# A change to a kernel

A Trainium2 kernel in raw Bass. Each change is traced through the code before it is run; then its result is given, and at the end why.

## The inputs

From the reference program:

~~~python
kernel_name = 'mk_seq_postln_d1_jaxref_r8_d1e1ea'
~~~

The reference program's inputs, by name, type and shape:

~~~text
L0_attn_x: float32 [2, 1024, 256]
L0_attn_wq_w: float32 [256, 256]
L0_attn_wq_b: float32 [256]
L0_attn_wk_w: float32 [64, 256]
L0_attn_wk_b: float32 [64]
L0_attn_wv_w: float32 [64, 256]
L0_attn_wv_b: float32 [64]
L0_attn_cp_w: float32 [256, 256]
L0_attn_cp_b: float32 [256]
L0_ffn_gate_w: float32 [16, 256]
L0_ffn_gate_b: float32 [16]
L0_ffn_w1_shared: float32 [256, 176]
L0_ffn_w2_shared: float32 [176, 256]
L0_ffn_w3_shared: float32 [256, 176]
L0_ffn_w1_routed: float32 [16, 256, 176]
L0_ffn_w2_routed: float32 [16, 176, 256]
L0_ffn_w3_routed: float32 [16, 256, 176]
~~~

## The kernel

This version passes the check below. Parts that the changes do not touch are left out, as marked.

~~~python
from contextlib import ExitStack
import concourse.bass as bass
import numpy as np
from concourse import mybir
F32 = mybir.dt.float32
F32R = mybir.dt.float32r
BF16 = mybir.dt.bfloat16
U16 = mybir.dt.uint16
U32 = mybir.dt.uint32
ALU = mybir.AluOpType
ACT = mybir.ActivationFunctionType
AX_X = mybir.AxisListType.X
P = 128
B, T, C = 2, 1024, 256
NH, G = 16, 4
NKV = NH // G
HD = C // NH
KVW = NKV * HD
KC = C // P
TT = T // P
HALF = 512
NHALF = T // HALF
TH = HALF // P
NE, HID, TOPK = 16, 176, 4
# ... lines 25 to 31 left out
GROUPS = B * T // HALF
PROBROWS = 3 * NE
PAIRS = ((0, 0), (0, 1), (0, 2), (1, 0), (1, 1), (2, 0))
ROWS = len(PAIRS) * HD
MROWS = 2
QROWS = ROWS + MROWS
NSLOT = 3
# ... lines 39 to 45 stand in the diff
REG = B * T + P
META = 3 * TOPK
ROW = C + META
NTILE = 2 * -(-(B * T * TOPK // P + NE) // 2)
NRP = NTILE // 2
NSHP = NT // 2
# ... lines 52 to 54 left out
FAR = B * T * TOPK
NXS, NYS, NSEL, AHEAD = 3, 2, 6, 3
NSCAT = 8
HEADGROUPS = [(b, q, g) for b in range(B) for q in range(NHALF) for g in range(NKV)]
NK = len(HEADGROUPS)
def max_units(q):
    if q:
        return [(i, (h,), c, HALF, c0) for i in range(TH, TT) for h in range(G) for c0, c in ((0, HALF), (HALF, (i + 1) * P - HALF))]
    units = [(0, (0, 1, 2, 3), P, P, 0)] + [(1, (h, h + 1), 2 * P, 2 * P, 0) for h in (0, 2)]
    units += [(i, (h,), (i + 1) * P, HALF, 0) for i in (2, 3) for h in range(G)]
    return units
# ... lines 66 to 75 stand in the diff
def rows_items(b, q):
    items = []
    for s in range(TH + 3):
        for lag, name in ((0, "yT"), (1, "cp"), (2, "ln"), (3, "x1T")):
            if 0 <= s - lag < TH:
                items.append((name, b, q * TH + s - lag))
    items += [("gate", b, q), ("route", b, q), ("rank", b, q)]
    return items + ([("list", 0)] if (b, q) == (B - 1, NHALF - 2) else [])
S_KINDS = ("proj", "v", "smax", "mrow", "norm", "cp", "gate", "rank", "list")
T_KINDS = ("wT", "xT", "st", "yT", "x1T")
STEPS = [(k, n) for k, (_, q, _) in enumerate(HEADGROUPS) for n in range(len(exp_steps(q)))]
# ... lines 87 to 90 left out
def span(kind, item):
    if kind == "xT":
        return 0.44, 0.48, 0
    if kind == "proj":
# ... lines 95 to 97 left out
    if kind == "smax":
        q = HEADGROUPS[item[1]][1]
        i, heads, n, _, c0 = max_units(q)[item[2]]
        extra = 0.7 if item[2] == len(max_units(q)) - 1 else 0
        return len(heads) * (n / 2400 + (0.062 if c0 + n == (i + 1) * P else 0.009)), 0, (len(heads) * n + 65) / 960 + extra
    if kind == "mrow":
        return 0.15, 0, 0.3
    if kind in ("st", "pv"):
        n = HALF - exp_steps(HEADGROUPS[item[1]][1])[item[2]][1]
# ... lines 107 to 113 stand in the diff
    return ("st", k, len(exp_steps(HEADGROUPS[k][1])) - 1, G - 1)
def weight_units():
    after = {("wA", 0, 3): [("evac", 0)]}
    units = [("wA", 3 * c, min(3 * c + 3, NX)) for c in range(6)]
    units += [("wB", 3 * c, min(3 * c + 3, NX)) for c in range(6)]
    units += [("wU", e) for e in range(10)]
    projected = [("split", B - 1, m, half) for m in range(KC + 1) for half in range(NHALF)] + [("v", B - 1), ("wT", 3)]
    after[("wB", 0, 3)] = projected
    after[("wU", 1)] = [("kload", B - 1, half) for half in range(NHALF)]
    after[("wU", 2)] = [("pv", NK // B - 1, len(exp_steps(1)) - 1)]
    after[("wU", 5)] = [("qload", s) for s in range(NK // 2)]
    after[("wU", 7)] = [("pv", 11, len(exp_steps(HEADGROUPS[11][1])) - 1)]
    after[("wU", 9)] = [("pv", 13, len(exp_steps(HEADGROUPS[13][1])) - 1)]
    return [(u, after.get(u, [])) for u in units]
# ... lines 128 to 134 stand in the diff
        need = []
        if kind == "proj":
            _, b, m, half = item
            need = [("xT", b, KC - 1, half), ("wT", 1)]
            if b:
                need += [("kload", b - 1, half), ("qload", 2 * half), ("qload", 2 * half + 1)]
        elif kind == "v":
            need = [("xT", item[1], KC - 1, NHALF - 1), ("wT", 2)]
        elif kind == "xT" and item[1]:
            need = [("v", item[1] - 1), ("proj", item[1] - 1, KC, 1)]
        elif kind == "split":
            need = [("proj",) + item[1:]]
        elif kind == "kload":
            need = [("split", item[1], 0, item[2])]
            if item[1:] == (0, 0):
                need.append(("split", 0, 1, 0))
        elif kind == "qload":
            s = item[1]
            b, q, g = HEADGROUPS[2 * s]
            need = [("split", b, 1 + g // 2, q)]
            if s >= NSLOT:
                last = 2 * (s - NSLOT) + 1
                need.append(("st", last, len(exp_steps(HEADGROUPS[last][1])) - 1, G - 1))
# ... lines 158 to 163 stand in the diff
                need.append(("mrow", item[1] - 1))
        elif kind == "st":
            _, k, n, h = item
            need = [("mrow", k)]
            step = STEP_NO[(k, n)]
            if step >= NPROB:
                need.append(("pv",) + STEPS[step - NPROB])
        elif kind == "pv":
            _, k, n = item
            need = [("st", k, n, G - 1), ("v", HEADGROUPS[k][0])]
            if n == 0 and k:
                need.append(("evac", k - 1))
        elif kind == "evac":
            need = [("pv", item[1], len(exp_steps(HEADGROUPS[item[1]][1])) - 1)]
            if item[1] >= 2:
                need.append(("norm", item[1] - 2))
        elif kind == "norm":
            need = [("evac", item[1])]
            b, q, _ = HEADGROUPS[item[1]]
            if b:
                need.append(("yT", b - 1, q * TH + TH - 1))
        elif kind == "yT":
            _, b, i = item
            need = [("norm", (b * NHALF + i // TH) * NKV + NKV - 1)]
        elif kind == "cp":
            need = [("yT",) + item[1:], ("wT", 3)]
        elif kind == "ln":
            need = [("cp",) + item[1:]]
        elif kind == "x1T":
            need = [("ln",) + item[1:]]
        elif kind == "gate":
            need = [("x1T", item[1], item[2] * TH + TH - 1)]
        elif kind == "route":
            need = [("gate",) + item[1:]]
        elif kind == "rank":
            need = [("route",) + item[1:]]
        elif kind == "list":
            need = [("rank", B - 1, NHALF - 2)]
# ... lines 202 to 223 left out
    def put(item):
# ... lines 225 to 239 left out
        if kind in ("split", "cp") or kind == "st" and item[3] == G - 1 and exp_steps(HEADGROUPS[item[1]][1])[item[2]][2]:
# ... lines 241 to 248 left out
        elif kind in ("kload", "qload"):
            clock["sp"] = end = t if item == ("qload", 0) else t + 0.65 * len(PAIRS)
            end += LAND
        elif kind == "mrow":
            clock["sp"] = max(clock["sp"], end) + 0.65
            end = clock["sp"] + LAND - 0.65
        elif kind in ("ln", "gate"):
            clock["sp"] = max(clock["sp"], end) + 0.65
        done[item] = end
        seq.append(item)
        if kind == "rank":
            scatters.extend((end, ("scat",) + item[1:] + (n,)) for n in range(TH * TOPK))
    def scatter():
        at_, item = scatters.pop(0)
        seq.append(item)
        clock["pool"] = max(clock["pool"], at_) + 1.05
    def behind(last):
        busy = clock["pe"]
        if background and (last or clock["sp"] <= busy and len(parts) < 3
                           and all(done.get(n, busy + 1.0) <= busy for n in background[0][1])):
            u = background.pop(0)[0]
            if u == ("wB", 0, 3):
                clock["pool"] = max(clock["pool"], clock["pe"]) + 3.7
                seq.append(("wzero",))
            clock["sp"] = max(clock["sp"], clock["pe"]) + (2.6 if u[0] == "wB" else 1.3)
            seq.append(("wload",) + u)
            parts.append((clock["sp"] + LAND_W, u))
        if lows and (last or lows[0][0] <= busy and clock["dve"] <= busy + 0.3):
            u = lows.pop(0)[1]
            clock["dve"] = max(clock["dve"], busy) + 1.43
            seq.append(("wlow",) + u)
        if parts and not (parts[0][1][0] == "wB" and lows) and (
                last or parts[0][0] <= busy and clock["act"] <= busy + 0.3
                and (parts[0][1][0] == "wB" or clock["pool"] <= busy)):
            u = parts.pop(0)[1]
            clock["act"] = max(clock["act"], busy) + (1.6 if u[0] == "wB" else 0.8)
            if u[0] == "wB":
                lows.append((clock["act"] + HOP, u))
            else:
                clock["pool"] = max(clock["pool"], clock["act"]) + 1.7
            seq.append(("wsplit",) + u)
        if scatters and (last or max(scatters[0][0], clock["pool"]) <= busy + 1.0):
            scatter()
    exps = [("st", k, n, h) for k, n in STEPS for h in range(G)]
    pvs = [("pv", k, n) for k, n in STEPS]
    loads = []
    for s in range(NK // 2):
        b, q, g = HEADGROUPS[2 * s]
        if g == 0:
            loads.append(("kload", b, q))
# ... lines 299 to 316 stand in the diff
        found = []
        for rank, stream in enumerate(streams):
            if at[rank] == len(stream):
                continue
            item = stream[at[rank]]
# ... lines 322 to 324 left out
            wait = max(0.0, t - clock["pe"])
            for engine, kinds in (("act", ("split", "evac")), ("dve", ("ln", "route"))):
                if item[0] in kinds:
                    wait = max(0.0, ready(item) - max(clock[engine], clock["pe"]))
            if stream is ahead and at[-1] < len(exps) and clock["dve"] - clock["pe"] > pace:
                wait = max(wait, 0.3)
            found.append((wait if wait > 0.05 else 0.0, rank))
        return sorted(found)
    def take(rank):
        item = streams[rank][at[rank]]
        at[rank] += 1
        put(item)
        for e, busy in enumerate(span(item[0], item)):
            left[e] -= busy
# ... lines 339 to 346 left out
        for item in seq[state[2]:]:
# ... lines 348 to 377 left out
def rows_steps():
    b, q = B - 1, NHALF - 1
    steps = []
    for s in range(TH + 3):
        steps.append([(name, b, q * TH + s - lag) for lag, name in ((0, "yT"), (1, "cp"), (2, "ln"), (3, "x1T"))
# ... lines 383 to 385 left out
SEQ = plan()
# ... lines 387 to 393 left out
S_NO, T_NO = count(*S_KINDS), count(*T_KINDS)
BEFORE_LATE = {"S": sum(i[0] in S_KINDS for i in SEQ), "T": sum(i[0] in T_KINDS for i in SEQ)}
PV_NO, EVAC_NO = count("pv"), count("evac")
PROJ_NO, CP_NO, LN_NO = count("proj"), count("cp"), count("ln")
SEL_NO = {item: n + 1 for n, item in enumerate(
    i for i in SEQ if i[0] == "st" and i[3] == G - 1 and exp_steps(HEADGROUPS[i[1]][1])[i[2]][2])}
# ... lines 400 to 406 stand in the diff
AORDER = [u for u in WORDER if u[0] != "wB"]
BORDER = [u for u in WORDER if u[0] == "wB"]
def attention_moe(nc, x, wq_w, wq_b, wk_w, wk_b, wv_w, wv_b, cp_w, cp_b, gate_w, gate_b,
                  w1_shared, w2_shared, w3_shared, w1_routed, w2_routed, w3_routed,
                  rot_q, rot_k, expert_of, iota_e, out):
    xs_dram = nc.dram_tensor("xs_scratch", (NX * REG, ROW), F32, kind="Internal").ap()
    y4_dram = nc.dram_tensor("y4_scratch", (FAR, C), F32, kind="Internal").ap()
    ctx = ExitStack()
    with ctx:
        def sem(name):
            return ctx.enter_context(nc.semaphore(name))
# ... lines 418 to 420 left out
        def sb(name, shape, dt=F32):
            width = 2 if dt is BF16 else 4
            size = -(-int(np.prod(shape[1:])) * width // 32) * 32
# ... lines 424 to 431 left out
        ones_b = sb("ones_b", [P, P], BF16)
# ... lines 433 to 437 left out
        gb_b = sb("gb_b", [P, NE])
        iota_b = sb("iota_b", [P, NE])
        regb = sb("regb", [P, NE])
        m128 = sb("m128", [P, NE])
        one16 = sb("one16", [P, NE])
        base = sb("base", [P, NE])
# ... lines 444 to 494 left out
        weights = place[0]
        wB = sb("wB", [P, NX, C], F32R)
# ... lines 497 to 509 left out
        wq_n = sb("wq_n", [P, KC, C])
        wk_n = sb("wk_n", [KVW, C])
# ... lines 512 to 514 left out
        rq = sb("rq", [P, KC, P])
        rk = sb("rk", [KVW, KVW])
        bq_n = sb("bq_n", [P, KC])
        bk_n = sb("bk_n", [KVW, 1])
# ... lines 519 to 524 left out
        xT = sb("xT", [P, KC, T])
        rest = sb("rest", [P, NREST, HALF])
        kp = sb("kp", [KVW, 3, T], BF16)
        KS = [sb("KS0", [QROWS, NKV, T], BF16)]
        V = [sb("V0", [P, TT, NKV, 2 * HD])]
# ... lines 530 to 534 left out
        KS.append(sb("KS1", [QROWS, NKV, T], BF16))
        V.append(sb("V1", [P, TT, NKV, 2 * HD]))
        y = [sb(f"y{i}", [P, TH, C]) for i in range(2)]
        O = sb("O", [P, 2, HALF])
        yT = sb("yT", [P, 2, KC, P])
# ... lines 540 to 551 left out
        psG = pb("psG", [P, 2, 2, P], F32, moe)
        psR2 = pb("psR2", [P, HALF], F32, moe)
        psY = pb("psY", [P, 2, HALF], F32, moe)
        moe.close()
        att = ExitStack()
        psS = pb("psS", [P, 4, HALF], F32, att)
# ... lines 558 to 569 stand in the diff
        s_T = sem("s_T")
        s_Tfree = sem("s_Tfree")
        s_part1 = sem("s_part1")
        s_part2 = sem("s_part2")
        s_part3 = sem("s_part3")
        s_kload = [[sem(f"s_kload{b}_{h}") for h in range(NHALF)] for b in range(B)]
# ... lines 576 to 646 left out
        def loads_of(u):
            return {"wA": 2 if u[1] == 0 else 1, "wB": 4 if u[1] == 0 else 2, "wU": 2}[u[0]]
        @block.sync
        def _(sp):
            def xload(b, half):
                t0 = b * T + half * HALF
# ... lines 653 to 670 stand in the diff
            def queries_part(s, part):
                b, q, g = HEADGROUPS[2 * s]
                m = g // 2
                sp.wait_ge((s_part1, s_part2, s_part3)[part], PROJ_NO[("proj", b, 1 + m, q)])
                for a, pair in enumerate(PAIRS):
                    if pair[0] == part:
                        sp.dma_start(QS[a * HD:(a + 1) * HD, QAT[s % NSLOT], :, :],
                                     qp[:, m, part, q * HALF:(q + 1) * HALF]).then_inc(s_qload[s % NSLOT], 16)
            def load_weights(u):
# ... lines 680 to 688 left out
                if u[0] == "wA":
                    parts = [(wA_raw[:, :, 1, :], slice(0, KA))]
                else:
                    parts = [(wB_raw[0:KB, :, :], slice(KA, HID)), (wB_raw[KB2:KB2 + KB, :, :], slice(KA, HID))]
                for to, rows in parts:
                    if lo == 0:
                        sp.dma_start(to[:, 0, :], w2_shared[rows, :]).then_inc(s, 16)
                    e0 = max(lo, 1)
                    sp.dma_start(to[:, e0:hi, :],
                                 w2_routed[e0 - 1:hi - 1, rows, :].rearrange("e h d -> h e d")).then_inc(s, 16)
            def freed(u):
                if u == ("wB", 0, 3):
                    sp.wait_ge(s_wzero, 1)
                    sp.wait_ge(s_part3, len(PROJ_NO))
                    sp.wait_ge(s_Sfree, max(S_NO[("v", B - 1)], S_NO[("proj", B - 1, KC, 1)]))
                    sp.wait_ge(s_Tfree, T_NO[("wT", 3)])
                elif u == ("wU", 1):
                    for half in range(NHALF):
                        sp.wait_ge(s_kload[B - 1][half], 16 * len(PAIRS))
                elif u == ("wU", 2):
                    sp.wait_ge(s_pv, PV_NO[("pv", NK // B - 1, len(exp_steps(1)) - 1)])
# ... lines 710 to 712 left out
                elif u in (("wU", 7), ("wU", 9)):
                    last = 11 if u[1] == 7 else 13
                    sp.wait_ge(s_pv, PV_NO[("pv", last, len(exp_steps(HEADGROUPS[last][1])) - 1)])
            def run(item):
# ... lines 717 to 723 left out
                elif kind == "qload":
                    s = item[1]
                    if s >= NSLOT:
                        last = 2 * (s - NSLOT) + 1
                        sp.wait_ge(s_T, T_NO[("st", last, len(exp_steps(HEADGROUPS[last][1])) - 1, G - 1)])
# ... lines 729 to 734 left out
                    if s == 3:
                        sp.wait_ge(s_const, CONSTS)
                        sp.dma_start(xs_dram[NE * REG:NE * REG + NE * P, :].rearrange("(m p) c -> p m c", p=P),
                                     padrow[:, :].unsqueeze(1).to_broadcast([P, NE, ROW])).then_inc(s_pad, 16)
# ... lines 739 to 755 left out
            def pads(e0):
                if e0 == 0:
                    sp.wait_ge(s_bi, 1)
                _, rows = nc.values_load_multi_w_load_instructions(
# ... lines 760 to 768 left out
            for n in range(NRP):
# ... lines 770 to 773 left out
                if n % 2 == 0:
                    _, rows = nc.values_load_multi_w_load_instructions(
# ... lines 776 to 780 left out
                for t in range(2):
                    sp.dma_start(xs[:, n % NXS, t, :], xs_dram[bass.ds(rows[2 * (n % 2) + t], P), :]).then_inc(s_xs[n % NXS], 16)
# ... lines 783 to 797 left out
        def _(pool):
            chain = [0]
            def link(ins):
                chain[0] += 1
                ins.then_inc(s_pool, 1)
                pool.wait_ge(s_pool, chain[0])
            for m in (ident, ident_b, mask_b, padrow):
                nc.gpsimd.memset(m[:, :], 0.0).then_inc(s_const, 1)
            for m in (tri_b, ones_b):
                nc.gpsimd.memset(m[:, :], 1.0).then_inc(s_const, 1)
            pool.wait_ge(s_const, 6)
            for m in (ident, ident_b):
                nc.gpsimd.affine_select(out=m[:, :], in_=m[:, :], compare_op=ALU.not_equal, fill=1.0, base=0,
                                        pattern=[[-1, P]], channel_multiplier=1).then_inc(s_const, 1)
            nc.gpsimd.affine_select(out=mask_b[:, :], in_=mask_b[:, :], compare_op=ALU.is_ge, fill=NEG, base=0,
                                    pattern=[[-1, P]], channel_multiplier=1).then_inc(s_const, 1)
            nc.gpsimd.affine_select(out=tri_b[:, :], in_=tri_b[:, :], compare_op=ALU.is_ge, fill=0.0, base=-1,
                                    pattern=[[1, P]], channel_multiplier=-1).then_inc(s_const, 1)
            nc.gpsimd.memset(eps_pow[:, :], -0.5).then_inc(s_const, 1)
            nc.gpsimd.memset(padrow[:, ID], -1.0).then_inc(s_const, 1)
            pool.dma_start(cp_n[:, :, :], cp_w.rearrange("(m p) c -> p m c", p=P)).then_inc(s_wload2, 16)
            pool.dma_start(cpb_b[:, :], cp_b.partition_broadcast(P)).then_inc(s_wload2, 16)
            pool.dma_start(gb_b[:, :], gate_b.partition_broadcast(P)).then_inc(s_wload2, 16)
            pool.dma_start(iota_b[:, :], iota_e.partition_broadcast(P)).then_inc(s_wload2, 16)
            nc.gpsimd.iota(x1row[:, :, DT], pattern=[[P * TOPK, NT], [1, TOPK]], base=-FAR, channel_multiplier=TOPK,
                           allow_small_or_imprecise_dtypes=True).then_inc(s_const, 1)
            nc.gpsimd.iota(jcol[:, :], pattern=[[0, 1]], base=0, channel_multiplier=1,
# ... lines 825 to 830 stand in the diff
                if n == 0:
                    pool.wait_ge(s_slot, h + 1)
                    pool.wait_ge(s_const, CONSTS)
                nc.gpsimd.indirect_dma_start(
                    xs_dram, bass.IndirectOffsetOnAxis(ap=slotu[:, h, i, k:k + 1], axis=0),
                    x1row[:, tile_of(b, q * TH + i), :], None, bounds_check=NX * REG - 1,
                    oob_is_err=False).then_inc(s_scat[h], 16)
            def run(item):
                kind = item[0]
                if kind == "split":
                    _, b, m, half = item
                    n = PROJ_NO[("proj", b, m, half)] - 1
                    rows = KVW if m == 0 else P
                    part = (kp if m == 0 else qp[:, m - 1, :, :])[:, :, half * HALF:(half + 1) * HALF]
                    pool.wait_ge(s_part2, n + 1)
                    nc.gpsimd.tensor_tensor(part[:, 2, :], rest[0:rows, n % NREST, :], part[:, 1, :], ALU.subtract).then_inc(s_part3, 1)
                elif kind == "norm":
                    b, i = divmod(item[1], NHALF * NKV)
                    if item[1] == 0:
                        pool.wait_ge(s_wload2, 16 * WLOADS2)
                    if i == 0:
                        pool.wait_ge(s_T, T_NO[("xT", b, KC - 1, NHALF - 1)])
                    row = x1[:, tile_of(b, i), :]
                    nc.gpsimd.tensor_tensor(row, row, cpb_b[:, :], ALU.add).then_inc(s_res, 1)
                elif item in SEL_NO:
                    _, k, n, _ = item
                    pool.wait_ge(s_Tfree, T_NO[item])
# ... lines 858 to 864 left out
                elif kind == "wzero":
                    pool.wait_ge(s_part3, len(PROJ_NO))
                    pool.wait_ge(s_Sfree, max(S_NO[("v", B - 1)], S_NO[("proj", B - 1, KC, 1)]))
# ... lines 868 to 883 left out
            def choose(n):
# ... lines 885 to 889 left out
                link(nc.gpsimd.tensor_tensor(prs[:, j, :, :, :], xs[:, n % NXS, :, C + TOPK:ROW].rearrange("p t (a k) -> p t a k", a=2),
                                             eqs[:, j, :, :].unsqueeze(2).to_broadcast([P, 2, 2, TOPK]), ALU.mult))
                for k in (2, 1):
                    link(nc.gpsimd.tensor_tensor(prs[:, j, :, :, 0:k], prs[:, j, :, :, 0:k], prs[:, j, :, :, k:2 * k], ALU.add))
                nc.gpsimd.tensor_scalar(dst[:, j, :], prs[:, j, :, 1, 0], float(FAR), None, ALU.add).then_inc(s_sel, 1)
# ... lines 895 to 901 left out
            for n in range(NSCAT):
                scatter_rows(B - 1, NHALF - 1, n)
            for n in range(AHEAD):
                choose(n)
            for n in range(NRP):
                if n + AHEAD < NRP:
                    choose(n + AHEAD)
                send(n)
                if NSCAT + n < TH * TOPK:
                    scatter_rows(B - 1, NHALF - 1, NSCAT + n)
            for n in range(NSHP):
                pool.wait_ge(s_var2, n + 1)
# ... lines 914 to 922 stand in the diff
                kind = item[0]
                if kind in T_KINDS:
                    ps = psR2 if item in LATE else psT[:, (T_NO[item] - 1) % 3, :]
                if kind == "st":
                    _, k, n, h = item
                    c0 = exp_steps(HEADGROUPS[k][1])[n][1]
# ... lines 929 to 931 left out
                    act.wait_ge(s_T, T_NO[item])
                    nc.scalar.activation(prob[:, step % NPROB, h, 0:HALF - c0], ps[:, 0:HALF - c0], ACT.Exp).then_inc(s_Tfree, 1)
                elif kind == "evac":
                    k = item[1]
                    if k >= 2:
                        act.wait_ge(s_S, S_NO[("norm", k - 2)])
                    act.wait_ge(s_pv, PV_NO[("pv", k, len(exp_steps(HEADGROUPS[k][1])) - 1)])
                    nc.scalar.copy(O[:, k % 2, :], psO[:, :]).then_inc(s_evac, 1)
                elif kind == "wT":
                    act.wait_ge(s_T, T_NO[item])
                    if item[1] == 0:
                        nc.scalar.copy(wqT[:, :, :], ps.rearrange("p (k o) -> p k o", k=KC)).then_inc(s_Tfree, 1)
                    elif item[1] == 1:
# ... lines 945 to 947 left out
                        nc.scalar.copy(bk[:, :], ps[0:KVW, o + KC:o + KC + 1]).then_inc(s_Tfree, 1)
                        act.wait_ge(s_Tfree, T_NO[item])
                    elif item[1] == 2:
                        o = KC * KVW
                        nc.scalar.copy(wvT[:, :, :], ps[:, 0:o].rearrange("p (k o) -> p k o", k=KC)).then_inc(s_bias, 1)
                        nc.scalar.copy(gwT[:, :, :], ps[:, o:o + KC * NE].rearrange("p (k o) -> p k o", k=KC)).then_inc(s_Tfree, 1)
                    else:
                        nc.scalar.copy(cpT[:, :, :], ps.rearrange("p (k o) -> p k o", k=KC)).then_inc(s_Tfree, 1)
                elif kind == "xT":
                    _, b, k, half = item
                    if b and (k, half) == (0, 0):
                        act.wait_ge(s_S, max(S_NO[("v", b - 1)], S_NO[("proj", b - 1, KC, 1)]))
                    act.wait_ge(s_T, T_NO[item])
                    nc.scalar.copy(xT[:, k, half * HALF:(half + 1) * HALF], ps).then_inc(s_Tfree, 1)
                elif kind == "proj":
                    _, b, m, half = item
                    rows = KVW if m == 0 else P
# ... lines 965 to 975 left out
                elif kind == "split":
                    _, b, m, half = item
                    n = PROJ_NO[("proj", b, m, half)] - 1
                    rows = KVW if m == 0 else P
                    part = (kp if m == 0 else qp[:, m - 1, :, :])[:, :, half * HALF:(half + 1) * HALF]
                    act.wait_ge(s_Sfree, S_NO[("proj", b, m, half)])
                    nc.scalar.copy(part[:, 1, :], rest[0:rows, n % NREST, :]).then_inc(s_part2, 1)
                elif kind == "yT":
                    act.wait_ge(s_T, T_NO[item])
                    nc.scalar.copy(yT[:, item[2] % 2, :, :], ps[:, 0:C].rearrange("p (k t) -> p k t", k=KC)).then_inc(s_Tfree, 1)
                elif kind == "x1T":
# ... lines 987 to 990 left out
                    act.wait_ge(s_T, T_NO[item])
                    nc.scalar.copy(x1T[:, :, (i % TH) * P:(i % TH + 1) * P],
                                   ps[:, 0:C].rearrange("p (k t) -> p k t", k=KC)).then_inc(s_Tfree, 1)
# ... lines 994 to 997 left out
                elif kind == "wsplit":
                    u = item[1:]
                    act.wait_ge(s_w[u], 16 * loads_of(u))
                    if u[0] == "wB":
# ... lines 1002 to 1004 left out
                        nc.scalar.copy(wB[0:KB2, u[1]:u[2], :], wB_raw[0:KB2, u[1]:u[2], :]).then_inc(s_whi, 1)
# ... lines 1006 to 1071 left out
                                         bias=sh2[:, n, t:t + 1]).then_inc(s_norm2, 1)
        @block.vector
        def _(dve):
            chain = [0]
            def link(ins):
# ... lines 1077 to 1092 stand in the diff
                    dve.wait_ge(s_S, S_NO[item])
# ... lines 1094 to 1099 stand in the diff
                    rows = KVW if m == 0 else P
                    part = (kp if m == 0 else qp[:, m - 1, :, :])[:, :, half * HALF:(half + 1) * HALF]
                    bias = bk[:, 0:1] if m == 0 else bq[:, m - 1:m]
                    dve.wait_ge(s_part1, n + 1)
                    if n >= NREST:
                        dve.wait_ge(s_part3, n - NREST + 1)
                    nc.vector.scalar_tensor_tensor(out=rest[0:rows, n % NREST, :], in0=ps[0:rows, 0:HALF], scalar=bias,
                                                   in1=part[:, 0, :], op0=ALU.add, op1=ALU.subtract).then_inc(s_Sfree, 1)
                elif kind == "v":
                    b = item[1]
                    nc.vector.tensor_tensor(V[b][:, :, :, 0:HD], ps[:, 0:HALF].rearrange("p (i v d) -> p i v d", i=TT, v=NKV),
                                            bv_b[:, :].rearrange("p (v d) -> p v d", v=NKV).unsqueeze(1)
                                            .to_broadcast([P, TT, NKV, HD]), ALU.add).then_inc(s_Sfree, 1)
                elif kind == "smax":
                    _, k, n = item
                    q = HEADGROUPS[k][1]
                    i, heads, cols, dist, c0 = max_units(q)[n]
# ... lines 1117 to 1121 left out
                    if n == len(max_units(q)) - 1:
# ... lines 1123 to 1127 left out
                        nc.vector.scalar_tensor_tensor(out=M2[:, 1, :], in0=mx, scalar=-1.0, in1=M2[:, 0, :],
                                                       op0=ALU.mult, op1=ALU.subtract).then_inc(s_m2, 1)
# ... lines 1130 to 1134 left out
                elif kind == "norm":
                    k = item[1]
                    b, q, g = HEADGROUPS[k]
                    if g == 0 and k >= 2 * NKV:
                        dve.wait_ge(s_T, T_NO[("yT", b - 1, q * TH + TH - 1)])
                    if k:
                        dve.wait_ge(s_Sfree, S_NO[("norm", k - 1)])
# ... lines 1142 to 1144 left out
                    nc.vector.tensor_tensor(y[q][:, :, g * KVW:(g + 1) * KVW].rearrange("p i (h d) -> p i h d", h=G),
                                            ps[:, :, :, 0:HD], rc4.to_broadcast([P, TH, G, HD]), ALU.mult).then_inc(s_Sfree, 1)
                elif kind == "cp":
# ... lines 1148 to 1152 left out
                    nc.vector.tensor_tensor(r[:, n % 3, :], ps[:, 0:C], x1[:, tile_of(b, i), :], ALU.add).then_inc(s_Sfree, 1)
# ... lines 1154 to 1156 left out
                    nc.vector.tensor_scalar(ve1[:, n % 3, :], mv1[:, n % 3, 1:2], EPS, None, ALU.add).then_inc(s_var, 1)
                elif kind == "ln":
# ... lines 1159 to 1161 left out
                    nc.vector.tensor_scalar(x1[:, tile_of(b, i), :], r[:, n % 3, :], mv1[:, n % 3, 0:1], rs1[:, n % 3, 0:1],
                                            ALU.subtract, ALU.mult).then_inc(s_x1, 1)
                elif kind == "gate":
                    nc.vector.tensor_copy(lg[:, :, :], ps[:, 0:TH * NE].rearrange("p (i e) -> p i e", i=TH)).then_inc(s_Sfree, 1)
                elif kind == "route":
# ... lines 1167 to 1185 left out
                    with nc.allow_low_precision("0 or 1 and their sums below 2, exact in bf16"):
                        nc.vector.tensor_reduce(out=pick[:, :, :], in_=hit[:, :, :, :].rearrange("p i k e -> p i e k"),
                                                op=ALU.add, axis=AX_X).then_inc(s_pick, 1)
# ... lines 1189 to 1192 left out
                elif kind == "rank":
# ... lines 1194 to 1197 left out
                    nc.vector.tensor_tensor(base[:, :], ps[:, TH * NE:TH * NE + NE], base[:, :], ALU.add).then_inc(s_Sfree, 1)
# ... lines 1199 to 1216 left out
            def tile_list(item):
                rest_of = item in LATE
                dve.wait_ge(s_Sfree, S_NO[item])
                if rest_of:
                    nc.vector.tensor_copy(BI[:, :], base[0:1, :]).then_inc(s_bi, 1)
# ... lines 1222 to 1243 left out
                nc.vector.tensor_copy(rep[:, 1, :], er[:, 3:4].to_broadcast([P, P])).then_inc(s_rep, 1)
# ... lines 1245 to 1256 left out
            def product(m):
# ... lines 1258 to 1260 left out
                nc.vector.tensor_tensor(z[:, :, :], h1[:, :, :], psH[:, :, HID:2 * HID], ALU.mult).then_inc(s_z, 1)
# ... lines 1262 to 1285 left out
            def scaled(m):
                dve.wait_ge(s_down, m + 1)
                if shared(m):
# ... lines 1289 to 1292 left out
                    for t, s in enumerate((s_y0, s_y1)):
                        row = x1[:, 2 * n + t, :]
                        nc.vector.scalar_tensor_tensor(out=row, in0=psY[:, t, 0:C], scalar=0.5, in1=row,
                                                       op0=ALU.mult, op1=ALU.add).then_inc(s, 1)
# ... lines 1297 to 1301 left out
                nc.vector.tensor_scalar(ys[:, n % NYS, 1, :], psY[:, 1, 0:C], prs[:, n % NSEL, 1, 0, 0:1], None,
                                        ALU.mult).then_inc(s_y1, 1)
# ... lines 1304 to 1326 left out
            def token_sums(n):
                i = 2 * n
                dve.wait_ge(s_y4a[n], 16)
                link(nc.vector.tensor_tensor(y4[:, i, 0:2, :], y4[:, i, 0:2, :], y4[:, i, 2:4, :], ALU.add))
                link(nc.vector.tensor_tensor(y4[:, i, 0, :], y4[:, i, 0, :], y4[:, i, 1, :], ALU.add))
                link(nc.vector.tensor_tensor(x1[:, i, :], x1[:, i, :], y4[:, i, 0, :], ALU.add))
# ... lines 1333 to 1339 left out
                nc.vector.tensor_scalar(ve2[:, n, :], mv2[:, n, :, 1], EPS, None, ALU.add).then_inc(s_var2, 1)
            def shifts(n):
                dve.wait_ge(s_rstd2, n + 1)
                nc.vector.scalar_tensor_tensor(out=sh2[:, n, :], in0=mv2[:, n, :, 0], scalar=-1.0, in1=rs2[:, n, :],
                                               op0=ALU.mult, op1=ALU.mult).then_inc(s_shift, 1)
            dve.wait_ge(s_y0, NPAIR)
            dve.wait_ge(s_y1, NPAIR)
            for n in range(NSHP):
                token_sums(n)
                if n:
                    shifts(n - 1)
            shifts(NSHP - 1)
# ... lines 1352 to 1358 stand in the diff
                    ps = psR if kind in S_KINDS else psR2
                    if kind in S_KINDS:
                        pe.wait_ge(s_Sfree, S_NO[item] - 1)
                    else:
                        pe.wait_ge(s_Tfree, T_NO[item] - 1)
                elif kind in S_KINDS:
                    if S_NO[item] > 4:
                        pe.wait_ge(s_Sfree, S_NO[item] - 4)
                    ps = psS[:, (S_NO[item] - 1) % 4, :]
                elif kind in T_KINDS:
                    if T_NO[item] > 3:
                        pe.wait_ge(s_Tfree, T_NO[item] - 3)
                    ps = psT[:, (T_NO[item] - 1) % 3, :]
                if kind == "st":
                    _, k, n, h = item
                    b, q, g = HEADGROUPS[k]
# ... lines 1375 to 1377 left out
                    mm(ps[:, 0:HALF - c0], KS[b][:, g, j * P:(j + 1) * P],
                       QS[:, QAT[(k // 2) % NSLOT], g % 2 * G + h, c0:HALF], start=True, stop=True).then_inc(s_T, 1)
                elif kind == "pv":
                    _, k, n = item
                    b, q, g = HEADGROUPS[k]
# ... lines 1383 to 1388 left out
                    else:
                        pe.wait_ge(s_Tfree, T_NO[st])
# ... lines 1391 to 1395 left out
                elif kind == "smax":
                    _, k, n = item
                    b, q, g = HEADGROUPS[k]
                    i, heads, cols, dist, c0 = max_units(q)[n]
# ... lines 1400 to 1404 left out
                    for e, h in enumerate(heads):
                        last = mm(ps[:, e * dist:e * dist + cols],
                                  QS[0:ROWS, QAT[(k // 2) % NSLOT], g % 2 * G + h, (i - TH * q) * P:(i - TH * q + 1) * P],
                                  KS[b][0:ROWS, g, c0:c0 + cols], start=True, stop=not masked)
                        if masked:
                            d = e * dist + cols - P
                            last = mm(ps[:, d:d + P], ident_b[:, :], mask_b[:, :], start=False, stop=True)
                    last.then_inc(s_S, 1)
                elif kind == "mrow":
# ... lines 1414 to 1416 left out
                elif kind == "norm":
                    k = item[1]
                    pe.wait_ge(s_evac, k + 1)
                    for i in range(TH):
                        last = nc.tensor.transpose(ps[:, i * P:(i + 1) * P], O[:, k % 2, i * P:(i + 1) * P], ident[:, :])
                    last.then_inc(s_S, 1)
# ... lines 1423 to 1434 stand in the diff
                            mm(ps[:, o + m:o + m + 1], rq[:, m, :], bq_n[:, m:m + 1], start=True, stop=True)
                        last = mm(ps[0:KVW, o + KC:o + KC + 1], rk[:, :], bk_n[:, :], start=True, stop=True)
                    elif item[1] == 2:
                        pe.wait_ge(s_wload1, 16 * WLOADS1)
                        for k in range(KC):
# ... lines 1440 to 1442 left out
                    else:
                        pe.wait_ge(s_wload2, 16 * WLOADS2)
# ... lines 1445 to 1449 left out
                elif kind == "xT":
                    _, b, k, half = item
                    pe.wait_ge(s_x[b][half], 16)
                    for i in range(TH):
                        last = nc.tensor.transpose(ps[:, i * P:(i + 1) * P],
                                                   x1[:, tile_of(b, half * TH + i), k * P:(k + 1) * P], ident[:, :])
                    last.then_inc(s_T, 1)
                elif kind == "proj":
                    _, b, m, half = item
                    rows = KVW if m == 0 else P
                    wT = wkT if m == 0 else wqT[:, :, (m - 1) * P:m * P]
                    pe.wait_ge(s_Tfree, T_NO[("xT", b, KC - 1, half)])
                    for k in range(KC):
                        last = mm(ps[0:rows, 0:HALF], wT[:, k, :],
                                  xT[:, k, half * HALF:(half + 1) * HALF], start=(k == 0), stop=(k == KC - 1))
                    last.then_inc(s_S, 1)
                elif kind == "v":
                    pe.wait_ge(s_Tfree, T_NO[("xT", item[1], KC - 1, NHALF - 1)])
                    if item[1] == 0:
                        pe.wait_ge(s_Tfree, T_NO[("wT", 2)])
                    for i in range(TT):
                        for k in range(KC):
                            last = mm(ps[:, i * KVW:(i + 1) * KVW], xT[:, k, i * P:(i + 1) * P], wvT[:, k, :],
                                      start=(k == 0), stop=(k == KC - 1))
                    last.then_inc(s_S, 1)
                elif kind == "yT":
                    _, b, i = item
                    k = (b * NHALF + i // TH) * NKV + NKV - 1
                    pe.wait_ge(s_Sfree, S_NO[("norm", k)])
# ... lines 1479 to 1481 left out
                elif kind == "cp":
                    _, b, i = item
                    pe.wait_ge(s_Tfree, max(T_NO[("yT", b, i)], T_NO[("wT", 3)]))
                    for k in range(KC):
                        last = mm(ps[:, 0:C], yT[:, i % 2, k, :], cpT[:, k, :], start=(k == 0), stop=(k == KC - 1))
# ... lines 1487 to 1494 left out
                elif kind == "gate":
                    _, b, q = item
                    pe.wait_ge(s_Tfree, T_NO[("x1T", b, q * TH + TH - 1)])
# ... lines 1498 to 1521 left out
            pe.wait_ge(s_Tfree, BEFORE_LATE["T"])
            pe.wait_ge(s_evac, NK)
# ... lines 1524 to 1541 left out
            def up(m):
# ... lines 1543 to 1561 left out
                for t in range(2):
                    e = expert(m, t)
                    parts = [(a, k, n) for a, n in ((xh, 0), (xh, 1), (xl, 0)) for k in range(KC)]
# ... lines 1565 to 1616 left out
    half = HD // 2
# ... lines 1618 to 1632 left out
def kernel(**inputs):
# ... lines 1634 to 1639 left out
    for name, a in [(n, _np.ascontiguousarray(inputs[n])) for n in _INS] + shape_constants():
# ... lines 1641 to 1643 left out
        args.append(nc.dram_tensor(f"in_{name}_dram", a.shape, _mybir.dt.from_np(a.dtype), kind="ExternalInput").ap())
    args.append(nc.dram_tensor("out_0_dram", (B * T, C), _mybir.dt.float32, kind="ExternalOutput").ap())
# ... lines 1646 to 1648 left out
~~~

## The check

Each version is built for the chip and then run in the instruction-level simulator with its race detector on. The run must end, and the outputs must be finite and agree with the reference within bounds. A version can fail by a data race, a semaphore race, a deadlock, NaN or inf, wrong values, a read of memory that it has not written, or a refusal by the build. The simulator fills memory that was never written with NaN and refuses most reads of bytes that still belong to an earlier tile.

## Change 1, to the kernel above

~~~diff
--- before.py
+++ after.py
@@ -39,7 +39,8 @@
 NPROB = 3
 assert NHALF * NKV == TT
 NREST = 4
-WLOADS, WLOADS1, WLOADS2 = 7, 3, 4
+WLOADQ, WLOADK, WLOADS1, WLOADS2 = 2, 4, 3, 4
+WARM = 9
 NT = B * TT
 NX = NE + 1
 KA, KB, KB2 = P, HID - P, 64
@@ -66,10 +67,9 @@
 def exp_steps(q):
     return [(j, max(0, P * (j - TH * q)), j >= TH * q) for j in range(TH * (q + 1))]
 def first_items(b):
-    items = [("xT", b, k, 0) for k in range(KC)] + [("proj", b, 0, 0), ("proj", b, 1, 0)]
-    items += [("xT", b, k, 1) for k in range(KC)]
-    if b == 0:
-        items = [("wT", 0), ("wT", 1)] + items + [("wT", 2)]
+    weights = [("wT", 0), ("wT", 1)] if b == 0 else []
+    items = [("xT", b, k, 0) for k in range(KC)] + weights + [("proj", b, 0, 0), ("proj", b, 1, 0)]
+    items += [("xT", b, k, 1) for k in range(KC)] + ([("wT", 2)] if b == 0 else [])
     return items + [("v", b), ("proj", b, 2, 0)]
 def later_items(b):
     return [("proj", b, m, 1) for m in range(KC + 1)] + ([("wT", 3)] if b == 0 else [])
@@ -107,7 +107,7 @@
         return (n / 2400 + 0.003, n / 1200 + 0.05, 0) if kind == "st" else (n / 600 + 0.145, 0, 0)
     if kind == "rank":
         return 0.5, 0, 1.6 if item[1:] != (B - 1, NHALF - 2) else 5.6
-    return {"wT": (1.5, 0.7, 0), "split": (0, 0.51, 0), "evac": (0, 0.48, 0), "norm": (0.44, 0, 0.65), "yT": (0.22, 0.27, 0),
+    return {"wT": (1.0, 0.6, 0), "split": (0, 0.51, 0), "evac": (0, 0.48, 0), "norm": (0.44, 0, 0.65), "yT": (0.22, 0.27, 0),
             "cp": (0.86, 0, 1.2), "ln": (0, 0, 0.35), "x1T": (0.22, 0.27, 0), "gate": (1.76, 0, 0.25),
             "route": (0, 0.26, 3.4), "list": (0.25, 0, 0.75), "kload": (0, 0, 0), "qload": (0, 0, 0)}[kind]
 def last_exp(k):
@@ -128,7 +128,7 @@
 def plan(pace=6.0, far=4.0, slack=0.2, width=3):
     seq, done = [], {}
     background, parts, lows, scatters = weight_units(), [], [], []
-    clock = {"pe": 8.0, "act": 8.0, "dve": 10.0, "sp": 8.0, "pool": 8.0}
+    clock = {"pe": 5.5, "act": 6.0, "dve": 5.0, "sp": 4.0, "pool": 10.0}
     rings = {"T": [], "S": []}
     def ready(item):
         kind = item[0]
@@ -158,6 +158,8 @@
         elif kind == "smax":
             b, q, _ = HEADGROUPS[item[1]]
             need = [("kload", b, q), ("qload", item[1] // 2)]
+            if item[1] and item[2] == len(max_units(q)) - 1:
+                need.append(("mrow", item[1] - 1))
         elif kind == "mrow":
             need = [("smax", item[1], len(max_units(HEADGROUPS[item[1]][1])) - 1)]
             if item[1]:
@@ -299,18 +301,17 @@
         loads.append(("qload", s))
     ahead = first_items(0)
     for k in range(NK):
-        if k == 2:
-            ahead += later_items(0)
-        ahead += [("smax", k, n) for n in range(len(max_units(HEADGROUPS[k][1])))] + [("mrow", k)]
-    prep = first_items(1) + later_items(1)
+        ahead += [("smax", k, n) for n in range(len(max_units(HEADGROUPS[k][1])))]
+    prep = later_items(0) + first_items(1) + later_items(1)
     splits = [("split",) + i[1:] for i in ahead + prep if i[0] == "proj"]
     evacs = [("evac", k) for k in range(NK)]
+    mrows = [("mrow", k) for k in range(NK)]
     norms, rows = [], []
     for k, (b, q, g) in enumerate(HEADGROUPS):
         norms.append(("norm", k))
         if g == NKV - 1:
             rows += rows_items(b, q) if k < NK - 1 else []
-    streams = [splits, loads, evacs, ahead, pvs, norms, rows, prep, exps]
+    streams = [splits, loads, evacs, mrows, ahead, pvs, norms, rows, prep, exps]
     at = [0] * len(streams)
     left = [sum(span(i[0], i)[e] for stream in streams for i in stream) for e in range(3)]
     def choices():
@@ -400,7 +401,8 @@
 LASTCP, LASTGATE = ("cp", B - 1, TT - 1), ("gate", B - 1, NHALF - 1)
 LAST_AT = {0: LASTU[0:2], 1: LASTU[2:4], 3: LASTU[4:6], 4: LASTU[6:]}
 BASE, TOP = 16512, 229344
-CONSTS = 15
+CONSTS, MASKS = 15, 10
+ONES_PAIR = 1.00194549560546875
 QAT = (1, 2, 0)
 BOUNDED = "counted on the chip from 16 experts and 80 tiles"
 WORDER = [i[1:] for i in SEQ if i[0] == "wsplit"]
@@ -558,12 +560,13 @@
         psT = pb("psT", [P, 3, HALF], F32, att)
         psO = pb("psO", [P, HALF], F32, att)
         att.close()
-        s_wload = sem("s_wload")
+        s_wq = sem("s_wq")
+        s_wk = sem("s_wk")
         s_wload1 = sem("s_wload1")
         s_const = sem("s_const")
         s_wload2 = sem("s_wload2")
         s_bias = sem("s_bias")
-        s_ones = sem("s_ones")
+        s_ones = [sem(f"s_ones{b}") for b in range(B)]
         s_x = [[sem(f"s_xload{b}_{h}") for h in range(NHALF)] for b in range(B)]
         s_S = sem("s_S")
         s_Sfree = sem("s_Sfree")
@@ -653,18 +656,16 @@
                 i0 = b * TT + half * TH
                 sp.dma_start(x1[:, i0:i0 + TH, :],
                              x[t0:t0 + HALF, :].rearrange("(i p) c -> p i c", p=P)).then_inc(s_x[b][half], 16)
-            sp.dma_start(wq_n[:, :, :], wq_w.rearrange("(m p) c -> p m c", p=P)).then_inc(s_wload, 16)
-            sp.dma_start(rq[:, :, :], rot_q.rearrange("(m p) c -> p m c", p=P)).then_inc(s_wload, 16)
             xload(0, 0)
-            for m in range(KC):
-                sp.dma_start(bq_n[:, m:m + 1], wq_b[m * P:(m + 1) * P].rearrange("(p a) -> p a", a=1)).then_inc(s_wload, 16)
+            sp.dma_start(wq_n[:, :, :], wq_w.rearrange("(m p) c -> p m c", p=P)).then_inc(s_wq, 16)
+            sp.dma_start(rq[:, :, :], rot_q.rearrange("(m p) c -> p m c", p=P)).then_inc(s_wq, 16)
             xload(0, 1)
             sp.dma_start(wv_n[:, :], wv_w).then_inc(s_wload1, 16)
             def keys_part(b, half, part):
                 c = slice(half * HALF, (half + 1) * HALF)
                 sp.wait_ge((s_part1, s_part2, s_part3)[part], PROJ_NO[("proj", b, 0, half)])
                 if (part, half) == (0, 0):
-                    sp.wait_ge(s_ones, b + 1)
+                    sp.wait_ge(s_ones[b], 2)
                 for a, pair in enumerate(PAIRS):
                     if pair[1] == part:
                         sp.dma_start(KS[b][a * HD:(a + 1) * HD, :, c], kp[:, part, c]).then_inc(s_kload[b][half], 16)
@@ -825,6 +826,8 @@
                            allow_small_or_imprecise_dtypes=True).then_inc(s_const, 1)
             nc.gpsimd.iota(j128[:, :], pattern=[[0, 1]], base=0, channel_multiplier=P,
                            allow_small_or_imprecise_dtypes=True).then_inc(s_const, 1)
+            nc.gpsimd.memset(KS[1][:, :, :].bitcast(F32), ONES_PAIR).then_inc(s_ones[1], 1)
+            nc.gpsimd.memset(V[1][:, :, :, HD:2 * HD], 1.0).then_inc(s_ones[1], 1)
             def scatter_rows(b, q, n):
                 h = b * NHALF + q
                 i, k = divmod(n, TOPK)
@@ -914,9 +917,10 @@
                 nc.gpsimd.tensor_tensor(rs2[:, n, :], ve2[:, n, :], eps_pow[:, 0:2], ALU.pow).then_inc(s_rstd2, 1)
         @block.scalar
         def _(act):
-            act.dma_start(wk_n[:, :], wk_w).then_inc(s_wload, 16)
-            act.dma_start(rk[:, :], rot_k).then_inc(s_wload, 16)
-            act.dma_start(bk_n[:, :], wk_b.rearrange("(p a) -> p a", a=1)).then_inc(s_wload, 16)
+            act.dma_start(bq_n[:, :], wq_b.rearrange("(m p) -> p m", p=P)).then_inc(s_wk, 16)
+            act.dma_start(bk_n[:, :], wk_b.rearrange("(p a) -> p a", a=1)).then_inc(s_wk, 16)
+            act.dma_start(wk_n[:, :], wk_w).then_inc(s_wk, 16)
+            act.dma_start(rk[:, :], rot_k).then_inc(s_wk, 16)
             act.dma_start(gw_n[:, :], gate_w).then_inc(s_wload1, 16)
             act.dma_start(bv_b[:, :], wv_b.partition_broadcast(P)).then_inc(s_wload1, 16)
             def run(item):
@@ -1077,16 +1081,10 @@
                 chain[0] += 1
                 ins.then_inc(s_dve, 1)
                 dve.wait_ge(s_dve, chain[0])
-            for b in range(B):
-                nc.vector.memset(KS[b][:, :, :], 1.0).then_inc(s_ones, 1)
-                link(nc.vector.memset(V[b][:, :, :, HD:2 * HD], 1.0))
+            nc.vector.memset(KS[0][:, :, :].bitcast(F32), ONES_PAIR).then_inc(s_ones[0], 1)
+            nc.vector.memset(V[0][:, :, :, HD:2 * HD], 1.0).then_inc(s_ones[0], 1)
             nc.vector.memset(one16[:, :], 1.0)
             nc.vector.memset(nu[:, :], 0.0)
-            dve.wait_ge(s_wload2, 16 * WLOADS2)
-            nc.vector.tensor_scalar(m128[:, :], iota_b[:, :], float(P), None, ALU.mult)
-            nc.vector.tensor_scalar(base[:, :], iota_b[:, :], float(REG), None, ALU.mult)
-            nc.vector.tensor_scalar(regb[:, :], iota_b[:, :], float(REG), None, ALU.mult)
-            link(nc.vector.tensor_scalar(gb_b[:, :], gb_b[:, :], 0.5, None, ALU.add))
             def run(item):
                 kind = item[0]
                 if kind in S_KINDS:
@@ -1094,6 +1092,14 @@
                     ps = psR if item in LATE else psS[:, (S_NO[item] - 1) % 4, :]
                 if item == ("v", 0):
                     dve.wait_ge(s_wload1, 16 * WLOADS1)
+                    dve.wait_ge(s_ones[0], 2)
+                    dve.wait_ge(s_wload2, 16 * WLOADS2)
+                    nc.vector.tensor_scalar(m128[:, :], iota_b[:, :], float(P), None, ALU.mult)
+                    nc.vector.tensor_scalar(base[:, :], iota_b[:, :], float(REG), None, ALU.mult)
+                    nc.vector.tensor_scalar(regb[:, :], iota_b[:, :], float(REG), None, ALU.mult)
+                    link(nc.vector.tensor_scalar(gb_b[:, :], gb_b[:, :], 0.5, None, ALU.add))
+                elif item == ("v", 1):
+                    dve.wait_ge(s_ones[1], 2)
                 if kind == "proj":
                     _, b, m, half = item
                     n = PROJ_NO[item] - 1
@@ -1352,7 +1358,10 @@
         @block.tensor
         def _(pe):
             mm = nc.tensor.matmul
-            pe.wait_ge(s_const, CONSTS)
+            pe.wait_ge(s_const, 6)
+            for n in range(WARM):
+                mm(psS[:, 0, :], ones_b[:, :], ones_b[:, :].unsqueeze(1).to_broadcast([P, HALF // P, P]), start=True, stop=True)
+            pe.wait_ge(s_const, MASKS)
             def run(item):
                 kind = item[0]
                 if item in LATE and kind in S_KINDS + T_KINDS:
@@ -1423,12 +1432,13 @@
                 elif kind == "wT":
                     o = KC * KVW
                     if item[1] == 0:
-                        pe.wait_ge(s_wload, 16 * WLOADS)
+                        pe.wait_ge(s_wq, 16 * WLOADQ)
                         for k in range(KC):
                             for m in range(KC):
                                 last = mm(ps[:, k * C + m * P:k * C + (m + 1) * P], wq_n[:, m, k * P:(k + 1) * P],
                                           rq[:, m, :], start=True, stop=True)
                     elif item[1] == 1:
+                        pe.wait_ge(s_wk, 16 * WLOADK)
                         for k in range(KC):
                             mm(ps[:, k * KVW:(k + 1) * KVW], wk_n[:, k * P:(k + 1) * P], rk[:, :], start=True, stop=True)
                         for m in range(KC):
~~~

### Trace

1. Hunks in the diff's order.
 - Constants: `WLOADS=7` becomes `WLOADQ=2`, `WLOADK=4`; `WARM=9` is new.
 - `first_items`: for b=0, `wT 0` and `wT 1` move behind `xT` half 0.
 - `span`: the wT cost. `plan`: start clocks.
 - `ready`: the last smax of a group needs the previous mrow.
 - Streams: mrows become their own stream, and `later_items(0)` moves to prep.
 - `MASKS=10`, `ONES_PAIR`.
 - Semaphores `s_wq`, `s_wk`, `s_ones[b]`.
 - SP loads are reordered, and `keys_part` waits `s_ones[b]` at 2.
 - Pool memsets KS[1] and the ones columns of V[1].
 - ACT issues four loads on `s_wk`.
 - DVE memsets KS[0] and V[0]; its constant arithmetic moves into `("v", 0)`.
 - PE: warm-up matmuls into psS bank 0, a wait for `MASKS`, and split weight waits.

2. Load counts. `s_wq` gets wq_n and rq, 2 x 16 = 32, and the wait is `16 * WLOADQ` = 32. `s_wk` gets bq_n, bk_n, wk_n and rk, 64, and the wait is 64. Each is the full sum of its semaphore, so no partial completion can meet it. bq_n is read by `mm(... rq[:, m, :], bq_n[:, m:m + 1])` in wT 1, behind both waits. The load `wq_b.rearrange("(m p) -> p m")` fills [P, 2] from 256 numbers. Its last dim is strided, which costs descriptors but still names the right elements. `s_wload1` still gets wv_n, gw_n and bv_b, three loads.

3. `s_const`. Pool makes six memsets, waits for 6, then four affine_selects reach 10, then eps_pow, padrow and the three iotas reach 15. PE waits 6, and nothing increments past 6 until Pool has seen 6 itself. `ones_b` is written by then. `MASKS` = 10 covers ident, ident_b, mask_b and tri_b. The counts agree.

4. Warm-up. Nine matmuls write `psS[:, 0, :]`, 512 fp32 columns, exactly one bank. Operands are bf16, with a moving view of [P, 4, 128] at stride 0. Each has start=True. The next writer of that bank is the first S item, also on PE. Matmuls complete in program order, and no other engine reads the bank before `s_S` rises. Clean.

5. `s_ones`. b=0: two DVE increments, and the readers wait for 2. b=1: two Pool increments, and both readers wait for 2. The kload overwrites rows 0 to 95 behind that wait. `("v", 1)` on DVE waits for 2 before writing V[1]. Whether KS1 overlays another buffer is decided by left-out lines 530 to 534, so that is not judged.

6. What value does the KS memset write? `KS[b].bitcast(F32)` takes `ONES_PAIR = 1.00194549560546875`. A pair of bf16 ones is 0x3F803F80, whose mantissa is 0x3F80 = 16256, and 16256 / 2^23 = 0.001953125 - 0.0000152587890625 = 0.0019378662109375. The constant's fraction is 0.001953125 - 0.00000762939453125 = 16320 / 2^23, and 16320 = 0x3FC0. The low half is therefore bf16 0x3FC0 = 1.5, the high half 1.0. Even tokens get 1.5.
 Rows 0 to 95 are overwritten by kload; rows 96 and 97 (`MROWS = 2`) stay and are multiplied in `st` by whatever QS holds there. By `M2` and `mrow` that appears to be the negated row maximum in two parts. Even keys would be shifted by 1.5 of it and odd keys by 1.0, so the softmax no longer cancels. A value fault, visible only once st runs.

7. The reordered wT. What orders PE's read of wkT and wqT after ACT's copy? T numbering for b=0 now starts xT(0,0,0)=1, xT(0,1,0)=2, wT0=3, wT1=4. Before, it was wT0=1, wT1=2, xT=3 and 4. The proj code on PE is printed whole: `pe.wait_ge(s_Tfree, T_NO[("xT", b, KC - 1, half)])`, then `last = mm(ps[0:rows, 0:HALF], wT[:, k, :], xT[...])`. Before the change that wait was `s_Tfree >= 4`, which covered both weight copies. Now, for ("proj", 0, 0, 0), it is `s_Tfree >= 2`.

8. Is there another wait that covers it? S numbers 1 and 2 are below 5, so `if S_NO[item] > 4` adds nothing. Before it, wT 1 on PE waits `s_Tfree >= 4 - 3 = 1`. The `ready` entry `need = [("xT", ...), ("wT", 1)]` is only planning time: `put` arranges SEQ and issues no wait. The `ahead` stream is in order, so no other item from it stands between wT1 and proj. The streams before it hold splits, loads, evacs and mrows, all dependent on a proj or an smax. pvs, norms and rows depend on st, and exps, the st items themselves, depend on mrow. prep's first item is `("proj", 0, 0, 1)`, which reads the same weights and needs xT half 1, later in `ahead`. So PE issues wT 1's last matmul and then proj(0,0,0) directly.

9. Hand run. wT 1 on PE finishes and raises s_T to 4. ACT then waits `s_T >= 4` and copies psT into the K weights and the biases, its `s_Tfree` increment coming after. PE, having seen `s_Tfree >= 2`, reads `wkT[:, 0, :]` at once. wkT is written only by that copy, which starts after the final PE matmul of wT 1; nothing puts the proj matmul behind it. proj(0,1,0) reads `wqT`, copied at T 3, also with no wait for 3. The DVE reads of bk are chained through ACT's own proj work and are less exposed. For half 1 the xT numbers are 5 and 6, so that wait covers the weights; b=1 is covered too. The hole is half 0 of b=0.

10. The moved DVE arithmetic waits for `s_wload2` at 64 with all four Pool loads issued unconditionally, and it ends in `link`. The m128, base and regb results are read far later, behind that link's in-order semaphore. No cycle appears: Pool's new memsets wait for nothing. The M2 reuse is an order question over left-out waits 1123 to 1134; not judged.

11. Weighing. Two faults stand. The unordered read of wkT/wqT by PE against ACT's copy is met at the first projection, on every schedule, with the race detector on. The same read may also touch bytes not yet written (NaN fill), a second face of the same race. The 1.5 in the ones rows would give wrong values much later. The forecast is a data race at proj(0,0,0), with an unwritten read as the nearest alternative label.

Verdict before the run: it fails with a data race (chance of passing: 3 in 100).

### Result

The version was refused by the build.

~~~text
ValueError: Your last dimension for in_L0_attn_wq_b_dram ap.ap=[[1, 128], [128, 2]] isn't contiguous! This results in O(n) DMAs for 1 element each. Fix or silence with `dma_start(..., allow_slow_non_contiguous=True)` or `with nc.allow_non_contiguous_dma(reason=...)`, which add [1, 1] padding
  line 1656, in kernel: attention_moe(nc, *args)
  line 918, in attention_moe: @block.scalar
  line 920, in _: act.dma_start(bq_n[:, :], wq_b.rearrange("(m p) -> p m", p=P)).then_inc(s_wk, 16)
~~~

## Trying a fix

The message refuses one load: for `wq_b` the source pattern is `[[1, 128], [128, 2]]`. `rearrange("(m p) -> p m", p=P)` makes the last dimension two elements 128 apart. Step 2 admitted the stride but not the refusal. The change replaced two `[P, 1]` column loads with it. The repair needs those accepted loads on ACT; `s_wk` then receives 5 x 16 = 80, so `WLOADK` must be 5.

Two faults behind it are mended: steps 7 to 9, where the first projection waits for 2 while wT 1 is copied at 4; and step 6, where 0x3F803F80 is 1.0019378662109375. `later_items(0)` in `prep` can also let `("proj", 0, 0, 1)` pass `("proj", 0, 2, 0)`, against the order of `splits` that the `s_part2` and `s_part3` counts assume; a planning dependency fixes that order.

~~~diff
--- before.py
+++ after.py
@@ -40,5 +40,5 @@
 assert NHALF * NKV == TT
 NREST = 4
-WLOADQ, WLOADK, WLOADS1, WLOADS2 = 2, 4, 3, 4
+WLOADQ, WLOADK, WLOADS1, WLOADS2 = 2, 5, 3, 4
 WARM = 9
 NT = B * TT
@@ -137,4 +137,6 @@
             _, b, m, half = item
             need = [("xT", b, KC - 1, half), ("wT", 1)]
+            if (b, half) == (0, 1):
+                need.append(("proj", 0, KC, 0))
             if b:
                 need += [("kload", b - 1, half), ("qload", 2 * half), ("qload", 2 * half + 1)]
@@ -403,5 +405,5 @@
 BASE, TOP = 16512, 229344
 CONSTS, MASKS = 15, 10
-ONES_PAIR = 1.00194549560546875
+ONES_PAIR = 1.0019378662109375
 QAT = (1, 2, 0)
 BOUNDED = "counted on the chip from 16 experts and 80 tiles"
@@ -918,5 +920,6 @@
         @block.scalar
         def _(act):
-            act.dma_start(bq_n[:, :], wq_b.rearrange("(m p) -> p m", p=P)).then_inc(s_wk, 16)
+            for m in range(KC):
+                act.dma_start(bq_n[:, m:m + 1], wq_b[m * P:(m + 1) * P].rearrange("(p a) -> p a", a=1)).then_inc(s_wk, 16)
             act.dma_start(bk_n[:, :], wk_b.rearrange("(p a) -> p a", a=1)).then_inc(s_wk, 16)
             act.dma_start(wk_n[:, :], wk_w).then_inc(s_wk, 16)
@@ -1469,5 +1472,5 @@
                     rows = KVW if m == 0 else P
                     wT = wkT if m == 0 else wqT[:, :, (m - 1) * P:m * P]
-                    pe.wait_ge(s_Tfree, T_NO[("xT", b, KC - 1, half)])
+                    pe.wait_ge(s_Tfree, max(T_NO[("xT", b, KC - 1, half)], T_NO[("wT", 1)]))
                     for k in range(KC):
                         last = mm(ps[0:rows, 0:HALF], wT[:, k, :],
~~~

Each `wq_b` source is now 128 adjacent elements in the form that passed before, and PE waits for the full 80. The first projection waits for `s_Tfree` 4, which wT 1 raises without needing a projection, so no cycle appears. Both halves of the pair are 1.0. The risk is a hidden fault: the 3-D moving view of the warm-up, the wait at `MASKS`, or the reuse of `M2` under the changed plan. Passing is likelier than not. Chance of passing: 63 in 100.

The patched version passed the check.

The run confirms that the five-load form builds and that the patched version passes; it was not run on a chip. The column loads cure the refusal, though 256 one-element runs remain, and give up the merged `bq_n` load. The repair did not strictly need them: the message itself offers `allow_slow_non_contiguous=True`, which would keep the merged load and `WLOADK` at 4; no printed run tried it. The wait for `("wT", 1)` and the new `ONES_PAIR` mend the two faults found in steps 6 to 9, but no run tested either alone. The planning dependency guesses at left-out planner lines and may only add order. A wait guarded by `b == 0` would also serve.

## Why change 1 failed

In a raw Bass kernel like this one, the builder refuses a `dma_start` whose last dimension is not contiguous unless that is explicitly allowed; the rule comes from the message. The Trainium skill's DMA page gives the cost behind it: a strided last dimension lowers to one descriptor per element. Before the change, `.rearrange("(p a) -> p a", a=1)` gave each bias column a source of adjacent elements, which the builder accepts. The refusal ended the build, so no program existed.

The trace in hindsight. Step 2 went wrong. It saw the strided last dimension and closed with "costs descriptors but still names the right elements", treating it as a matter of cost without asking whether the builder allows it. The removed code showed the clue: `bq_n` was loaded one column at a time with `"(p a) -> p a", a=1`, and no printed allowance for non-contiguous DMA surrounds the new line.

Step 11 then ranked only run-time faults, although a build refusal precedes them all.

The arithmetic of step 6 and the deciding counts of steps 7 and 9 hold. The refused build exercised neither fault.

To carry over. When a change adds or rearranges a DMA load, for example by merging several per-column loads into one, write out the source pattern as [step, count] pairs. If the last dimension has a count above 1 and a step above 1, with no explicit allowance, expect this builder to refuse it in raw Bass before any race or value fault can be met.
